# Attention phase of a hand-scheduled decoder kernel: the slot in the TensorE step timetable at which the previous head group's last probability-times-value block is issued

A Trainium2 kernel in raw Bass, reviewed for correctness before it was run.

## The reference

~~~python
import numpy as np
import jax
import jax.numpy as jnp
def _softmax(x, axis=-1):
    return jax.nn.softmax(x, axis=axis)
def _gelu(x):
    return jax.nn.gelu(x, approximate=True)
def _silu(x):
    return jax.nn.silu(x)
def _sigmoid(x):
    return jax.nn.sigmoid(x)
def _layernorm(x, axis=-1, eps=1e-05):
    m = jnp.mean(x, axis=axis, keepdims=True)
    v = jnp.var(x, axis=axis, keepdims=True)
    return (x - m) / jnp.sqrt(v + eps)
def _scatter_add(tgt, idx, src, axis=0):
    return tgt.at[idx].add(src)
def _segment_sum(src, seg, n):
    return jax.ops.segment_sum(src, seg, n)
kernel_name = 'mk_decoder_preln_d1_seqx_r2_550fe2'
def setup_inputs(seed: int=0):
    np.random.seed(seed)
    _w = jnp.asarray
    def _rec_inputs():
        import jax
        import jax.numpy as jnp
        _rk = jax.random.key(seed)
        x = -0.0002928 + 1 * jax.random.normal(jax.random.fold_in(_rk, 1), (16, 224, 512), jnp.float32)
        _lenS = 224 - jax.random.randint(jax.random.fold_in(_rk, 7), (16,), 0, max(1, 224 // 4) + 1, jnp.int32)
        _lenS2 = 750 - jax.random.randint(jax.random.fold_in(_rk, 8), (16,), 0, max(1, 750 // 4) + 1, jnp.int32)
        _ctx_512P = jax.random.normal(jax.random.fold_in(_rk, 11), (16, 16, 256), jnp.float32)
        _ctx_512c = jax.random.dirichlet(jax.random.fold_in(_rk, 511), 0.3 * jnp.ones((16,), jnp.float32), (16, 750))
        _ctx_512t = jnp.einsum('bsk,bkd->bsd', _ctx_512c, _ctx_512P)
        _ctx_512t = _ctx_512t * jax.lax.rsqrt(jnp.mean(jnp.square(_ctx_512t)) + 1e-12) * 0.953939
        ctx_512 = -0.000514642 + 1.00011 * (_ctx_512t + 0.3 * jax.random.normal(jax.random.fold_in(_rk, 611), (16, 750, 256), jnp.float32))
        return (x, ctx_512)
    x, ctx_512 = _rec_inputs()
    def _L0_attn_setup():
        import jax, jax.numpy as jnp
        import numpy as np
        D_MODEL = 512
        RANK = 128
        INIT_ALPHA = 0.5
        key = jax.random.key(seed)
        ks = jax.random.split(key, 12)
        D, R = (D_MODEL, RANK)
        s = 0.02
        return {'x': jax.random.normal(ks[0], (4, 1024, D), dtype=jnp.float32), 'Wq': jax.random.normal(ks[1], (D, D), dtype=jnp.float32) * s, 'Wk': jax.random.normal(ks[2], (D, D), dtype=jnp.float32) * s, 'Wo': jax.random.normal(ks[3], (D, D), dtype=jnp.float32) * s, 'U_b': jax.random.normal(ks[4], (D, R), dtype=jnp.float32) * s, 'V_b': jax.random.normal(ks[5], (D, R), dtype=jnp.float32) * s, 'W_b': jax.random.normal(ks[6], (D, R), dtype=jnp.float32) * s, 'bias_b': jnp.zeros((D,), dtype=jnp.float32), 'U_t': jax.random.normal(ks[7], (D, R), dtype=jnp.float32) * s, 'V_t': jax.random.normal(ks[8], (D, R), dtype=jnp.float32) * s, 'W_t': jax.random.normal(ks[9], (D, R), dtype=jnp.float32) * s, 'X_t': jax.random.normal(ks[10], (D, R), dtype=jnp.float32) * s, 'bias_t': jnp.zeros((D,), dtype=jnp.float32), 'alpha': jnp.asarray(INIT_ALPHA, dtype=jnp.float32)}
    _L0_attn_all = _L0_attn_setup()
    _L0_attn_in = {k: v for k, v in _L0_attn_all.items() if k in ('Wq', 'Wk', 'Wo', 'U_b', 'V_b', 'W_b', 'bias_b', 'U_t', 'V_t', 'W_t', 'X_t', 'bias_t', 'alpha')}
    del _L0_attn_all
    def _L0_xattn_setup():
        import jax, jax.numpy as jnp
        import numpy as np
        DIM = 512
        LATENT_DIM = 256
        NUM_HEADS = 16
        HEAD_DIM = DIM // NUM_HEADS
        SCALE = HEAD_DIM ** (-0.5)
        key = jax.random.key(seed)
        k1, k2, k3, k4, k5 = jax.random.split(key, 5)
        B, xN, zN = (2, 1024, 1024)
        x = jax.random.normal(k1, (B, xN, DIM), dtype=jnp.float32)
        z = jax.random.normal(k2, (B, zN, LATENT_DIM), dtype=jnp.float32)
        Wq = jax.random.normal(k3, (DIM, DIM), dtype=jnp.float32) * DIM ** (-0.5)
        Wkv = jax.random.normal(k4, (2 * DIM, LATENT_DIM), dtype=jnp.float32) * LATENT_DIM ** (-0.5)
        Wo = jax.random.normal(k5, (DIM, DIM), dtype=jnp.float32) * DIM ** (-0.5)
        return {'x': x, 'z': z, 'Wq': Wq, 'Wkv': Wkv, 'Wo': Wo}
    _L0_xattn_all = _L0_xattn_setup()
    _L0_xattn_in = {k: v for k, v in _L0_xattn_all.items() if k in ('Wq', 'Wkv', 'Wo')}
    del _L0_xattn_all
    def _L0_ffn_setup():
        import jax, jax.numpy as jnp
        import numpy as np
        B, S, D, E, H, K = (64, 1024, 512, 32, 2048, 8)
        key = jax.random.key(seed)
        k0, k1, k2, k3 = jax.random.split(key, 4)
        x = jax.random.normal(k0, (B, S, D), jnp.float32)
        gate_w = jax.random.normal(k1, (E, D), jnp.float32) * (1.0 / np.sqrt(D))
        gate_b = jnp.zeros((E,), jnp.float32)
        w1 = jax.random.normal(k2, (E, D + 1, H), jnp.float32) * (1.0 / np.sqrt(D + 1))
        w2 = jax.random.normal(k3, (E, H + 1, D), jnp.float32) * (1.0 / np.sqrt(H + 1))
        return {'x': x, 'gate_w': gate_w, 'gate_b': gate_b, 'w1': w1, 'w2': w2}
    _L0_ffn_all = _L0_ffn_setup()
    _L0_ffn_in = {k: v for k, v in _L0_ffn_all.items() if k in ('gate_w', 'gate_b', 'w1', 'w2')}
    del _L0_ffn_all
    return {'x': x, 'ctx_512': ctx_512, 'L0_attn_Wq': _L0_attn_in['Wq'], 'L0_attn_Wk': _L0_attn_in['Wk'], 'L0_attn_Wo': _L0_attn_in['Wo'], 'L0_attn_U_b': _L0_attn_in['U_b'], 'L0_attn_V_b': _L0_attn_in['V_b'], 'L0_attn_W_b': _L0_attn_in['W_b'], 'L0_attn_bias_b': _L0_attn_in['bias_b'], 'L0_attn_U_t': _L0_attn_in['U_t'], 'L0_attn_V_t': _L0_attn_in['V_t'], 'L0_attn_W_t': _L0_attn_in['W_t'], 'L0_attn_X_t': _L0_attn_in['X_t'], 'L0_attn_bias_t': _L0_attn_in['bias_t'], 'L0_attn_alpha': _L0_attn_in['alpha'], 'L0_xattn_Wq': _L0_xattn_in['Wq'], 'L0_xattn_Wkv': _L0_xattn_in['Wkv'], 'L0_xattn_Wo': _L0_xattn_in['Wo'], 'L0_ffn_gate_w': _L0_ffn_in['gate_w'], 'L0_ffn_gate_b': _L0_ffn_in['gate_b'], 'L0_ffn_w1': _L0_ffn_in['w1'], 'L0_ffn_w2': _L0_ffn_in['w2']}
def reference(x, ctx_512, L0_attn_Wq, L0_attn_Wk, L0_attn_Wo, L0_attn_U_b, L0_attn_V_b, L0_attn_W_b, L0_attn_bias_b, L0_attn_U_t, L0_attn_V_t, L0_attn_W_t, L0_attn_X_t, L0_attn_bias_t, L0_attn_alpha, L0_xattn_Wq, L0_xattn_Wkv, L0_xattn_Wo, L0_ffn_gate_w, L0_ffn_gate_b, L0_ffn_w1, L0_ffn_w2):
    import jax
    import jax.numpy as jnp
    def _L0_attn_ref(x, Wq, Wk, Wo, U_b, V_b, W_b, bias_b, U_t, V_t, W_t, X_t, bias_t, alpha):
        import jax, jax.numpy as jnp
        import numpy as np
        D_MODEL = 512
        RANK = 128
        INIT_ALPHA = 0.5
        B, T, D = x.shape
        Q = x @ Wq.T
        K = x @ Wk.T
        counts = jnp.arange(1, T + 1, dtype=x.dtype)[None, :, None]
        Z = jnp.cumsum(x, axis=1) / counts
        a_b = Q @ V_b
        c_b = jnp.cumsum(K @ W_b, axis=1)
        bil = a_b * c_b @ U_b.T
        a_t = Q @ V_t
        c_t = jnp.cumsum(K @ W_t, axis=1)
        z_t = Z @ X_t
        tri = a_t * z_t * c_t @ U_t.T
        out = (bil + alpha * tri) / counts + (bias_b + alpha * bias_t)
        return out @ Wo.T
    def _L0_xattn_ref(x, z, Wq, Wkv, Wo):
        import jax, jax.numpy as jnp
        import numpy as np
        DIM = 512
        LATENT_DIM = 256
        NUM_HEADS = 16
        HEAD_DIM = DIM // NUM_HEADS
        SCALE = HEAD_DIM ** (-0.5)
        B, xN, _ = x.shape
        _, zN, _ = z.shape
        Q = (x @ Wq.T).reshape(B, xN, NUM_HEADS, HEAD_DIM)
        KV = (z @ Wkv.T).reshape(B, zN, 2, NUM_HEADS, HEAD_DIM)
        K = KV[:, :, 0]
        V = KV[:, :, 1]
        attn = jnp.einsum('bqhd,bkhd->bhqk', Q, K) * SCALE
        attn = jax.nn.softmax(attn, axis=-1)
        O = jnp.einsum('bhqk,bkhd->bqhd', attn, V).reshape(B, xN, DIM)
        return O @ Wo.T
    def _L0_ffn_ref(x, gate_w, gate_b, w1, w2):
        import jax, jax.numpy as jnp
        import numpy as np
        B, S, D, E, H, K = (64, 1024, 512, 32, 2048, 8)
        b, s, d = x.shape
        logits = jnp.einsum('bsd,ed->bse', x, gate_w) + gate_b
        probs = jax.nn.softmax(logits, axis=-2)
        vals_t, idx_t = jax.lax.top_k(probs.transpose(0, 2, 1), K)
        vals = vals_t.transpose(0, 2, 1)
        idx = idx_t.transpose(0, 2, 1)
        flat_idx = idx.reshape(b, K * E)
        tok = jnp.take_along_axis(x, flat_idx[:, :, None], axis=1)
        tok = tok.reshape(b, K, E, d)
        merged = jnp.einsum('bked,bke->bed', tok, vals)
        ones = jnp.ones(merged.shape[:-1] + (1,), merged.dtype)
        h = jnp.einsum('bei,eih->beh', jnp.concatenate([merged, ones], -1), w1)
        h = jax.nn.gelu(h, approximate=False)
        o = jnp.einsum('bej,ejo->beo', jnp.concatenate([h, ones], -1), w2)
        out_tok = jnp.einsum('beo,bke->bkeo', o, vals).reshape(b, K * E, d)
        out = jnp.zeros_like(x).at[jnp.arange(b)[:, None], flat_idx].add(out_tok)
        return out
    x = x + _L0_attn_ref(_layernorm(x, axis=-1), L0_attn_Wq, L0_attn_Wk, L0_attn_Wo, L0_attn_U_b, L0_attn_V_b, L0_attn_W_b, L0_attn_bias_b, L0_attn_U_t, L0_attn_V_t, L0_attn_W_t, L0_attn_X_t, L0_attn_bias_t, L0_attn_alpha)
    x = x + _L0_xattn_ref(_layernorm(x, axis=-1), ctx_512, L0_xattn_Wq, L0_xattn_Wkv, L0_xattn_Wo)
    x = x + _L0_ffn_ref(_layernorm(x, axis=-1), L0_ffn_gate_w, L0_ffn_gate_b, L0_ffn_w1, L0_ffn_w2)
    return x
_drawn_inputs = setup_inputs
def setup_inputs(seed=0):
    import zlib
    import numpy as np
    out = dict(_drawn_inputs(seed))
    spreads = {'L0_attn_bias_b': (0.0, 0.8), 'L0_attn_bias_t': (0.0, 2.0), 'L0_ffn_gate_b': (0.0, 0.8)}
    factors = {'L0_attn_Wq': 8.0,
     'L0_attn_Wk': 8.0,
     'L0_attn_U_b': 8.0,
     'L0_attn_V_b': 8.0,
     'L0_attn_W_b': 8.0,
     'L0_attn_U_t': 8.0,
     'L0_attn_V_t': 8.0,
     'L0_attn_W_t': 8.0,
     'L0_attn_X_t': 8.0,
     'ctx_512': 4.086,
     'L0_xattn_Wq': 8.0,
     'L0_xattn_Wkv': 3.671,
     'L0_xattn_Wo': 3.692,
     'L0_ffn_gate_w': 8.0,
     'L0_ffn_w1': 8.0,
     'L0_ffn_w2': 8.0}
    for name, (base, spread) in spreads.items():
        noise = np.random.default_rng([zlib.crc32(name.encode()), seed]).standard_normal(out[name].shape)
        drawn = base * np.exp(spread * noise) if base else spread * noise
        out[name] = jnp.asarray(drawn.astype(out[name].dtype))
    for name, factor in factors.items():
        out[name] = (out[name] * factor).astype(out[name].dtype)
    return out
~~~

## The kernel before

This version passed the check below.

Parts that the change does not touch are left out, as marked.

~~~python
from contextlib import ExitStack
import concourse.bass as bass
from concourse import mybir
F32 = mybir.dt.float32
F32R = mybir.dt.float32r
ALU = mybir.AluOpType
ACT = mybir.ActivationFunctionType
AX = mybir.AxisListType
P = 128
BANK = 512
TOPK = 8
EPS = 1e-5
NEG = -3.0e38
TIMETABLE = (
    [(0, s, j) for s, j in ((1, "v4"), (2, "v5"), (3, "q3"), (4, "k3.0"), (5, "k3.1"), (6, "xt0"),
                            (7, "xt1"), (9, "pz"), (11, "out0"), (11, "out1"), (15, "pc"),
                            (15, "pa"))]
    + [(1, s, j) for s, j in ((4, "mix0"), (4, "mix1"), (5, "ct0"), (5, "ct1"), (5, "ct2"),
                              (7, "ct3"), (8, "yt0"), (9, "yt1"), (11, "q0"), (13, "k0.0"),
                              (13, "k0.1"))]
    + [(2, s, j) for s, j in ((0, "rt0"), (1, "rt1"), (3, "gate"), (8, "q1"), (10, "k1.0"),
                              (11, "k1.1"), (13, "wt0"), (14, "wt1"))]
    + [(3, s, j) for s, j in ((1, "merge"), (4, "mt"), (5, "q2"), (7, "k2.0"), (9, "k2.1"),
                              (10, "v0"), (11, "v1"), (13, "v2"), (15, "v3"))]
)
NEXT = {"xt0", "xt1", "pz", "pc", "pa", "mix0", "mix1", "yt0", "yt1", "ct0", "ct1", "ct2", "ct3",
        "q0", "k0.0", "k0.1", "q1", "k1.0", "k1.1", "q2", "k2.0", "k2.1", "v0", "v1", "v2", "v3"}
PAST = {"out0", "out1", "rt0", "rt1", "gate", "wt0", "wt1", "merge", "mt"}
ORDER = [j for _, _, j in TIMETABLE]
STEPS = 16
UNIT_AT = 1
PV_AT = {6: 0, 10: 1}
LAST_PV_AT = 1
SUM_AT = {6: 0, 10: 1, 14: 2}
TURN_AT = 11
ROWS_AT = 14
LATE_AT = 2
MAXIMA = ((3, 0, 3, 0, 0, 2, 2, 1, 2, 2, 1),
          (0, 2, 1, 0, 2, 1, 3, 2, 2, 2, 1),
          (3, 2, 0, 0, 0, 2, 2, 2, 1, 2, 2),
          (1, 3, 1, 0, 2, 3, 0, 0, 2, 2, 2))
def maxima_at(kt, s):
    done = sum(MAXIMA[kt][:s])
    return range(done, done + sum(MAXIMA[kt][s:s + 1]))
def build(nc, x, ctx_in, aWq, aWk, aWo, U_b, V_b, W_b, bias_b, U_t, V_t, W_t, X_t, bias_t, alpha,
          xWq, xWkv, xWo, gate_w, gate_b, w1, w2, out):
    B, T, D = x.shape
    _, S, DC = ctx_in.shape
    R = V_b.shape[1]
    E, _, H = w1.shape
    NH = 16
    HD = D // NH
    SCALE = float(HD) ** -0.5
    KD, KC = D // P, DC // P
    TT = T // 2
    SK = 125
    NK = S // SK
    SC = (0, 376, S)
    G = KD
    LAST = B - 1
    assert T == 224 and NK * SK == S and R == P and G == 4 and 4 * HD == P and E == 32
    PRO = ["ct0", "ct1", "ct2", "ct3", "k0.0", "k0.1", "xt0", "xt1", "pz", "pc", "pa", "k1.0",
           "k1.1", "mix0", "mix1", "v0", "v1", "k2.0", "k2.1", "yt0", "yt1", "q0", "q1", "q2", "v2",
           "v3"]
    PRO_SCORES = {"q1": range(0, 6), "q2": range(6, 11), "v2": range(11, 16)}
    assert set(PRO) == NEXT and PRO[-2:] == ORDER[-2:]
    SEQ = {"pro": PRO, "first": [j for j in ORDER if j not in PAST], "mid": ORDER,
           "last": [j for j in ORDER if j not in NEXT], "tail": [j for j in ORDER if j in PAST]}
    N_PRO, N_FIRST, N_MID = len(PRO), len(SEQ["first"]), len(ORDER)
    BASE = {"pro": 0, "first": N_PRO, "mid": N_PRO + N_FIRST - N_MID,
            "last": N_PRO + N_FIRST - N_MID + N_MID * LAST}
    BASE["tail"] = BASE["last"] + len(SEQ["last"])
    assert N_MID % 2 == 0
    def place(job, kind):
        return BASE[kind] + SEQ[kind].index(job)
    def number(job, kind, b):
        n = place(job, kind)
        return b * N_MID + n if kind == "mid" else n
    def batch_of(job, kind, b):
        return b + 1 if job in NEXT else b - 1 if job in PAST else b
    def before(job, kind, b):
        n = SEQ[kind].index(job)
        if n >= 2:
            p = SEQ[kind][n - 2]
            return p, batch_of(p, kind, b)
        if kind == "pro":
            return None
        if kind == "tail":
            p = SEQ["last"][n - 2]
            return p, batch_of(p, "last", b - 1)
        return PRO[n - 2], b
    es = ExitStack()
    with es:
        def sem(name):
            return es.enter_context(nc.semaphore(name))
        def sb(stack, name, shape, dt=F32):
            return stack.enter_context(nc.sbuf_tensor(name, shape, dt))
        bank = [es.enter_context(nc.psum_tensor(f"bank{i}", [P, BANK], F32)) for i in range(8)]
        router = nc.dram_tensor("router", [B, E, T], F32).ap()
        o_rows = nc.dram_tensor("o_rows", [B, E, D], F32).ap()
        ident = sb(es, "ident", [P, P])
        merged_T = sb(es, "merged_T", [P, KD, E, B])
        b1_rows = sb(es, "b1_rows", [P, BANK])
        b1_loaded = sem("b1_loaded")
        SLOTS = 8
        D1, H1 = KD * P, H
        HC = H // BANK
        HT = BANK // P
        chunk_in = [sem(f"chunk_in{i}") for i in range(SLOTS)]
        ones = sb(es, "ones", [P, T])
        small = sb(es, "small", [P, 3, 2])
        halves, minus, eps_tile = small[:, 0, :], small[:, 1, :], small[:, 2, :]
        relay = sb(es, "relay", [1, 8])
        bias_row = sb(es, "bias_row", [TT, D])
        wo_T = sb(es, "wo_T", [P, KD, D])
        gate_T = sb(es, "gate_T", [P, KD, E])
        gate_bias = sb(es, "gate_bias", [E, 1])
        home = ExitStack()
        filled = [0]
        top = nc.sbuf_bytes_remaining
        def inside(name, rows, shape, dt=F32):
            n = 4
            for d in shape:
                n *= d
            filled[0] += -(-n // 32) * 32
            return sb(home, name, [rows] + shape, dt)
        def end_slot():
            rest = -filled[0] % (8 * H) // 4
            if rest:
                inside(f"rest{filled[0] // (8 * H)}", P, [rest])
        in_q = inside("in_q", P, [KD, 2 * R])
        in_k = inside("in_k", P, [KD, 2 * R])
        in_z = inside("in_z", P, [KD, R])
        mix_out = inside("mix_out", P, [2, D])
        a_mix = inside("a_mix", P, [2, T])
        inv_col = inside("inv_col", TT, [2])
        end_slot()
        inv_count = inside("inv_count", P, [T])
        wq_T = inside("wq_T", P, [KD, D])
        wk_T = inside("wk_T", P, [KC, D])
        c_mix = inside("c_mix", P, [2, T])
        end_slot()
        x_in = inside("x_in", TT, [2, D])
        ctx_nat = inside("ctx_nat", SK, [NK, DC])
        ctx_T = inside("ctx_T", P, [KC, S])
        end_slot()
        wv_T = inside("wv_T", P, [KC, D])
        yT = inside("yT", P, [KD, T])
        z_mix = inside("z_mix", P, [T])
        k_hi = inside("k_hi", P, [S], F32R)
        k_lo = inside("k_lo", P, [S], F32R)
        q_hi = inside("q_hi", P, [T], F32R)
        q_lo = inside("q_lo", P, [T], F32R)
        end_slot()
        x_loaded = sem("x_loaded")
        ctx_loaded = sem("ctx_loaded")
        with ExitStack() as st:
            n_aq = sb(st, "n_aq", [P, KD, D])
            n_ak = sb(st, "n_ak", [P, KD, D])
            n_ao = sb(st, "n_ao", [P, KD, D])
            n_xq = sb(st, "n_xq", [P, KD, D])
            n_xo = sb(st, "n_xo", [P, KD, D])
            n_kv = sb(st, "n_kv", [P, 2 * KD, DC])
            vv = sb(st, "vv", [P, KD, 2 * R])
            ww = sb(st, "ww", [P, KD, 2 * R])
            uu = sb(st, "uu", [P, 2, KD, R])
            ao_T = sb(st, "ao_T", [P, KD, D])
            n_gate = sb(st, "n_gate", [E, D])
            bcol = sb(st, "bcol", [P, 2, KD])
            bmix = sb(st, "bmix", [P, KD])
            bwide = sb(st, "bwide", [P, KD, TT])
            al = sb(st, "al", [P, 1])
            s_iz = sem("s_iz")
            s_id = sem("s_id")
            s_full = sem("s_full")
            s_out = sem("s_out")
            s_one = sem("s_one")
            s_cnt = sem("s_cnt")
            s_bias = sem("s_bias")
            def rows(w):
                return w.rearrange("(k p) n -> p k n", p=P)
            loads = [("xq", n_xq[:], rows(xWq)), ("ao", n_ao[:], rows(aWo)),
                     ("xo", n_xo[:], rows(xWo)), ("kv", n_kv[:], rows(xWkv)),
                     ("gate", n_gate[:], gate_w), ("aq", n_aq[:], rows(aWq)),
                     ("vb", vv[:, :, 0:R], rows(V_b)), ("vt", vv[:, :, R:2 * R], rows(V_t)),
                     ("ak", n_ak[:], rows(aWk)), ("wb", ww[:, :, 0:R], rows(W_b)),
                     ("wt", ww[:, :, R:2 * R], rows(W_t)), ("ub", uu[:, 0], rows(U_b)),
                     ("ut", uu[:, 1], rows(U_t)), ("xt", in_z[:], rows(X_t)),
                     ("gb", gate_bias[:], gate_b.rearrange("(p o) -> p o", o=1)),
                     ("bb", bcol[:, 0, :], bias_b.rearrange("(k p) -> p k", p=P)),
                     ("bt", bcol[:, 1, :], bias_t.rearrange("(k p) -> p k", p=P)),
                     ("al", al[:], alpha.to_broadcast((P, 1)))]
            loaded = {name: sem(f"loaded_{name}") for name, _, _ in loads}
            flips = []
            needs = {}
            for name, src, dst in (("xq", n_xq, wq_T), ("ao", n_ao, ao_T), ("xo", n_xo, wo_T)):
                needs[len(flips)] = name
                for i in range(KD):
                    flips.append([(src[:, o, i * P:(i + 1) * P], dst[:, i, :]) for o in range(KD)])
            needs[len(flips)] = "kv"
            for h, dst in ((0, wk_T), (1, wv_T)):
                for i in range(KC):
                    flips.append([(n_kv[:, h * KD + o, i * P:(i + 1) * P], dst[:, i, :])
                                  for o in range(KD)])
            NF = len(flips)
            N_SETUP = NF + 1 + 2 * KD + 2 + 1 + 1
            with nc.Block() as block:
                @block.sync
                def _(sp):
                    for name, dst, src in loads:
                        with nc.allow_non_contiguous_dma("bias columns"):
                            sp.dma_start(dst, src).then_inc(loaded[name], 16)
                    sp.dma_start(x_in[:], x[0, :, :].rearrange("(p t) d -> p t d", p=TT)
# ... lines 214 to 435 left out
        OUT = {"xt0": (xt_ready, 2, 0), "xt1": (xt_ready, 2, 1), "pz": (scanned, 3, 0),
# ... lines 437 to 478 left out
        with nc.Block() as block:
# ... lines 480 to 973 left out
                                    router_top(b - 1)
                                if (kt, s) == (2, 8):
                                    router_weight(b - 1)
                            if s == LATE_AT + 1:
                                if kt:
                                    normalise(b, kt - 1)
                                elif kind != "first":
                                    normalise(b - 1, G - 1)
                batches(dve, step)
            @block.tensor
            def _(pe):
                def fill(job, kind, b):
                    bb = batch_of(job, kind, b)
                    ps = bank_of(job, kind)
                    s, per, i = OUT[job]
                    prev = before(job, kind, b)
                    if prev:
                        wait_out(pe, *prev)
                    if job[:2] in ("xt", "yt", "rt"):
                        src = xr if job[0] == "r" else xh
                        if job[:2] == "xt":
                            pe.wait_ge(xh_ready, bb * 4 + 2)
                        elif job[:2] == "yt":
                            pe.wait_ge(xh_ready, bb * 4 + 4)
                        else:
                            pe.wait_ge(xr_ready, bb * 2 + 2)
                        for kk in range(2):
                            for t in range(2):
                                kd = 2 * i + kk
                                last = nc.tensor.transpose(
                                    tokens(ps[:, kk * T:(kk + 1) * T], t),
                                    src[:, t, kd * P:(kd + 1) * P], ident[0:TT, 0:TT])
                    elif job[:2] == "ct":
                        kc, half = i % 2, i // 2
                        pe.wait_ge(ctx_loaded, bb * 16 + 16)
                        for k in range(3):
                            last = nc.tensor.transpose(
                                ps[:, k * SK:(k + 1) * SK],
                                ctx_nat[:, half * 3 + k, kc * P:(kc + 1) * P], ident[0:SK, 0:SK])
                    elif job in ("pa", "pc", "pz"):
                        w = {"pa": in_q, "pc": in_k, "pz": in_z}[job]
                        pe.wait_ge(xt_ready, bb * 2 + 2)
                        for g in range(1 if job == "pz" else 2):
                            for kd in range(KD):
                                last = nc.tensor.matmul(ps[:, g * T:(g + 1) * T],
                                                        w[:, kd, g * R:(g + 1) * R], xT[:, kd, :],
                                                        start=(kd == 0), stop=(kd == KD - 1))
                    elif job[:3] == "mix":
                        pe.wait_ge(scanned, bb * 3 + 3)
                        for g in range(2):
                            last = nc.tensor.matmul(ps[0:TT, :], tokens(g_mix[:, g, :], i),
                                                    mix_out[:, g, :], start=(g == 0), stop=(g == 1))
                    elif job[0] == "q":
                        pe.wait_ge(yt_ready, bb * 2 + 2)
                        for kd in range(KD):
                            last = nc.tensor.matmul(ps[:, 0:T], wq_T[:, kd, i * P:(i + 1) * P],
                                                    yT[:, kd, :], start=(kd == 0),
                                                    stop=(kd == KD - 1))
                    elif job[0] == "k":
                        kt, c = i // 2, i % 2
                        pe.wait_ge(ctx_ready, bb * 4 + 4)
                        for kc in range(KC):
                            last = nc.tensor.matmul(ps[:, 0:SC[c + 1] - SC[c]],
                                                    wk_T[:, kc, kt * P:(kt + 1) * P],
                                                    ctx_T[:, kc, chunk(c)], start=(kc == 0),
                                                    stop=(kc == KC - 1))
                    elif job[0] == "v":
                        pe.wait_ge(ctx_ready, bb * 4 + 4)
                        for kc in range(KC):
                            last = nc.tensor.matmul(ps[0:SK, :], ctx_T[:, kc, i * SK:(i + 1) * SK],
                                                    wv_T[:, kc, :], start=(kc == 0),
                                                    stop=(kc == KC - 1))
                    elif job[:3] == "out":
                        pe.wait_ge(o_ready, bb * 4 + 4)
                        for kt in range(G):
                            last = nc.tensor.matmul(ps[0:TT, :], tokens(o_T[:, kt, :], i),
                                                    wo_T[:, kt, :], start=(kt == 0),
                                                    stop=(kt == G - 1))
                    elif job == "gate":
                        pe.wait_ge(rt_ready, bb * 2 + 2)
                        for kd in range(KD):
                            last = nc.tensor.matmul(ps[0:E, 0:T], gate_T[:, kd, :], rT[:, kd, :],
                                                    start=(kd == 0), stop=(kd == KD - 1))
                    elif job[:2] == "wt":
                        pe.wait_ge(weight_ready, bb + 1)
                        last = nc.tensor.transpose(ps[0:TT, 0:P], tokens(weight[:], i),
                                                   ident[:])
                    elif job == "merge":
                        pe.wait_ge(wt_ready, bb * 2 + 2)
                        for t in range(2):
                            for k in range(KD):
                                last = nc.tensor.matmul(
                                    ps[k * E:(k + 1) * E, 0:P], weight_T[:, t, :],
                                    xr[:, t, :].rearrange("n (p k) -> n k p", k=KD)[:, k, :],
                                    start=(t == 0), stop=(t == 1))
                    elif job == "mt":
                        pe.wait_ge(merged_ready, bb + 1)
                        last = nc.tensor.transpose(ps[:, 0:P], merged[:], ident[:])
                    last.then_inc(work_full, 1)
                def scores(b, kt, n):
                    j, t, c = n // 4, n // 2 % 2, n % 2
                    slot = kt
                    if n == 0:
                        pe.wait_ge(q_stacked[slot], b * 192 + 192)
                        pe.wait_ge(k_stacked[slot], b * 192 + 192)
                        if not (isint(b) and b == 0 and kt == 0):
                            pe.wait_ge(max_ready, b * 4 + kt)
                    elif n >= 3:
                        pe.wait_ge(s_drained, (b * 4 + kt) * 16 + (n - 2))
                    nc.tensor.matmul(bank[2 + n % 3][0:TT, 0:SC[c + 1] - SC[c]],
                                     q_st[slot][0:3 * HD, j, t * TT:(t + 1) * TT],
                                     k_st[slot][0:3 * HD, j, chunk(c)],
                                     start=True, stop=True).then_inc(s_full1, 1)
                def turn_max(b, kt):
                    pe.wait_ge(q_max_ready, b * 4 + (kt + 1))
                    nc.tensor.transpose(bank[2][0:8, 0:TT], q_max[:], ident[0:TT, 0:TT]
                                        ).then_inc(s_full1, 1)
                def scores_T(b, kt, u):
                    c, j = u // 4, u % 4
                    slot = kt
                    if u == 0:
                        pe.wait_ge(max_stacked[slot], b * 32 + 32)
                        if isint(b) and b == 0:
                            pe.wait_ge(constants, 1 + G)
                    if not (isint(b) and b == 0 and kt == 0 and u < 2):
                        pe.wait_ge(probs_ready, (b * 4 + kt) * 12 + (u - 1))
                    for kk in range(2):
                        k = 2 * c + kk
                        last = nc.tensor.matmul(bank[5 + u % 2][0:SK, kk * T:(kk + 1) * T],
                                                k_st[slot][:, j, k * SK:(k + 1) * SK],
                                                q_st[slot][:, j, :], start=True, stop=True)
                    last.then_inc(scores_ready, 1)
                def values(b, kt, c):
                    p = probs[(3 * kt + c) % 2]
                    if c == 0:
                        if not (isint(b) and b == 0 and kt == 0):
                            pe.wait_ge(o_ready, b * 4 + kt)
                    if kt == 0:
                        pe.wait_ge(v_ready, b * NK + 2 * (c + 1))
                    pe.wait_ge(probs_ready, (b * 4 + kt) * 12 + (4 * c + 4))
                    for kk in range(2):
                        for j in range(4):
                            col = kt * P + j * HD
                            last = nc.tensor.matmul(bank[7][j * HD:(j + 1) * HD, 0:T],
                                                    v[:, 2 * c + kk, col:col + HD],
                                                    p[:, j, kk * T:(kk + 1) * T],
                                                    start=(c == 0 and kk == 0),
                                                    stop=(c == 2 and kk == 1))
                    last.then_inc(pv_done, 1)
                def denominators(b, kt):
                    pe.wait_ge(keys_summed, (b * 4 + kt) * 3 + 3)
                    for j in range(4):
                        last = nc.tensor.matmul(bank[7][j * HD:(j + 1) * HD, T:2 * T],
                                                ones[0:SK, 0:HD], psum_keys[:, j, :],
                                                start=True, stop=True)
                    last.then_inc(den_done, 1)
                def last_values(kind, b, kt):
                    if kt:
                        values(b, kt - 1, 2)
                    elif kind != "first":
                        values(b - 1, G - 1, 2)
                def step(kind, b):
                    if kind in ("pro", "tail"):
                        if kind == "tail":
                            values(b - 1, G - 1, 2)
                            denominators(b - 1, G - 1)
                        for job in SEQ[kind]:
                            fill(job, kind, b)
                            if kind == "pro":
                                for n in PRO_SCORES.get(job, ()):
                                    scores(0, 0, n)
                                if job == "v2":
                                    turn_max(0, 0)
                        return
                    for kt in range(4):
                        nb, nk = (b, kt + 1) if kt < 3 else (b + 1, 0)
                        more = not (kt == 3 and kind == "last")
                        for s in range(STEPS):
                            if s == TURN_AT + 1 and more:
                                turn_max(nb, nk)
                            if s == LAST_PV_AT:
                                last_values(kind, b, kt)
                            if more:
                                for n in maxima_at(kt, s)[:1]:
                                    scores(nb, nk, n)
                            for job in jobs_at(kind, kt, s):
                                fill(job, kind, b)
                            if 0 <= s - UNIT_AT < 12:
                                scores_T(b, kt, s - UNIT_AT)
                            if more:
                                for n in maxima_at(kt, s)[1:]:
                                    scores(nb, nk, n)
                            if s == LATE_AT:
                                if kt:
                                    denominators(b, kt - 1)
                                elif kind != "first":
                                    denominators(b - 1, G - 1)
                            if s in PV_AT:
                                values(b, kt, PV_AT[s])
                batches(pe, step)
        lay.close()
        tok = sb(es, "tok", [P, 2, KD, 32])
        hid = sb(es, "hid", [P, 2, BANK])
        hid_T = sb(es, "hid_T", [P, 2, HT, P])
        b1_T = sb(es, "b1_T", [P, HT, HC, E])
        b2_row = sb(es, "b2_row", [B, 2, D])
        adder = sb(es, "adder", [P, 32])
        o_sb = sb(es, "o_sb", [P, 2, D])
        o_fin = sb(es, "o_fin", [B, 2, D])
        RW = 4
        GB = B // RW
        o_in = sb(es, "o_in", [P, GB, D])
        LEAD = [r * T % P for r in range(RW)]
        picks = sb(es, "picks", [P, GB, LEAD[1] + T + 64])
        b1_flipped = sem("b1_flipped")
        b1_ready = sem("b1_ready")
        cleared = sem("cleared")
        adder_ready = sem("adder_ready")
        b2_loaded = [sem(f"b2_loaded{i}") for i in range(2)]
        tok_ready = sem("tok_ready")
        h_full = sem("h_full")
        h_out = sem("h_out")
        ht_full = sem("ht_full")
        ht_biased = sem("ht_biased")
        ht_ready = sem("ht_ready")
        o_full = sem("o_full")
        o_copied = sem("o_copied")
        o_summed = sem("o_summed")
        o_out = sem("o_out")
        o_stored = sem("o_stored")
        picks_loaded = sem("picks_loaded")
        o_loaded = sem("o_loaded")
        fin_loaded = [sem(f"fin_loaded{g}") for g in range(GB)]
        scat_begun = sem("scat_begun")
        scat_full = sem("scat_full")
        fin_ready = sem("fin_ready")
        fin_stored = sem("fin_stored")
        NT = B * T // P
        PER = 2 * H // D
        rows_out = out.rearrange("b t d -> (b t) d").rearrange("(k p) d -> p k d", p=P)
        def fin(k):
            return ring[:, k // PER, k % PER * D:(k % PER + 1) * D]
        CYCLE = RW * T // P
        TURN = [0, 2, 4, 6, 1, 3, 5]
        def drained(k):
            return k // CYCLE * CYCLE + TURN.index(k % CYCLE) + 1
        def tile_at(n):
            return n // CYCLE * CYCLE + TURN[n % CYCLE]
        with nc.Block() as block:
            @block.sync
            def _(sp):
                def weights(i, e2, first, qs=range(4)):
                    e = i * 2 + e2
                    for q in qs if not first else ():
                        slot = e2 * 4 + q
                        if q < 2:
                            sp.wait_ge(h_full, i * 2 + (e2 - 1))
                        else:
                            sp.wait_ge(o_full, i * 2 + (e2 - 1))
                        load_chunk(sp, e, q, slot)
                    if 3 not in qs:
                        return
                    if not first:
                        sp.wait_ge(o_out, i * 2 + (e2 - 1))
                    sp.dma_start(b2_row[:, e2, :],
                                 w2[bass.ds(e, 1), H1, :].to_broadcast([B, D])
                                 ).then_inc(b2_loaded[e2], 16)
                weights(0, 0, True)
                weights(0, 1, True)
                sp.wait_ge(cleared, 2)
                for r in range(RW):
                    sp.dma_start(picks[r * E:(r + 1) * E, :, LEAD[r]:LEAD[r] + T],
                                 router.rearrange("(g r) e t -> r e g t", r=RW)[r]
                                 ).then_inc(picks_loaded, 16)
                with sp.Fori(1, E // 2 - 1) as i:
                    weights(i, 0, False)
                    weights(i, 1, False)
                end = E // 2 - 1
                weights(end, 0, False)
                weights(end, 1, False, (0, 1))
                def read_back(r, e0, e1):
                    sp.dma_start(o_in[r * E + e0:r * E + e1, :, :],
                                 o_rows.rearrange("(g r) e n -> r e g n", r=RW)[r, e0:e1, :, :]
                                 ).then_inc(o_loaded, 16)
                sp.wait_ge(o_stored, 16 * (E - 4))
                for r in range(RW):
                    read_back(r, 0, E // 2)
                for g in range(-(-NT // PER)):
                    sp.wait_ge(h_full if g < 2 else o_full, E - 1)
                    n = min(PER, NT - g * PER)
                    sp.dma_start(ring[:, g, 0:n * D].rearrange("p (k d) -> p k d", d=D),
                                 rows_out[:, g * PER:g * PER + n, :]).then_inc(fin_loaded[g], 16)
                weights(end, 1, False, (2, 3))
                sp.wait_ge(o_stored, 16 * (E - 1))
                for r in range(RW):
                    read_back(r, E // 2, E - 1)
                sp.wait_ge(o_out, E)
                for g in range(GB):
                    sp.dma_start(o_in[E - 1:P:E, g, :], o_fin[g * RW:(g + 1) * RW, 1, :]
                                 ).then_inc(o_loaded, 16)
            @block.gpsimd
            def _(pool):
                nc.gpsimd.memset(tok[:], 0.0).then_inc(cleared, 1)
                nc.gpsimd.memset(picks[:], 0.0).then_inc(cleared, 1)
                def keep_rows(i, e2):
                    e = i * 2 + e2
                    pool.wait_ge(o_out, i * 2 + (e2 + 1))
                    pool.dma_start(o_rows[:, bass.ds(e, 1), :].rearrange("b o n -> b (o n)"),
                                   o_fin[:, e2, :]).then_inc(o_stored, 16)
                with pool.Fori(0, E // 2 - 1) as i:
                    keep_rows(i, 0)
                    keep_rows(i, 1)
                keep_rows(E // 2 - 1, 0)
                pool.wait_ge(o_stored, 16 * (E - 1))
            @block.scalar
            def _(act):
                def hidden(i, e2, first):
                    e = i * 2 + e2
                    act.wait_ge(h_full, e + 1)
                    if not first:
                        act.wait_ge(ht_full, e - 1)
                    nc.scalar.copy(hid[:, e2, :], bank[e2][:]).then_inc(h_out, 1)
                    act.wait_ge(ht_biased, e + 1)
                    if not first:
                        act.wait_ge(o_full, e - 1)
                    nc.scalar.activation(hid_T[:, e2].rearrange("p t m -> p (t m)"),
                                         bank[2 + e2][:], ACT.Gelu).then_inc(ht_ready, 1)
                    act.wait_ge(o_full, e + 1)
                    if not first:
                        act.wait_ge(o_summed, e - 1)
                    nc.scalar.copy(o_sb[:, e2, :], bank[5 + e2][:]).then_inc(o_copied, 1)
                hidden(0, 0, True)
                hidden(0, 1, True)
                with act.Fori(1, E // 2) as i:
                    hidden(i, 0, False)
                    hidden(i, 1, False)
                for n in range(NT):
                    k = tile_at(n)
                    act.wait_ge(fin_ready, n + 1)
                    act.dma_start(rows_out[:, k, :], fin(k)).then_inc(fin_stored, 16)
                act.wait_ge(fin_stored, 16 * NT)
            @block.vector
            def _(dve):
                for c in range(HC):
                    part = slice(c * 32, (c + 1) * 32)
                    nc.vector.tensor_copy(adder[part, :], ident[part, part]
                                          ).then_inc(adder_ready, 1)
                dve.wait_ge(b1_flipped, 1)
                nc.vector.tensor_copy(b1_T[:].rearrange("p t c e -> p (t c e)"), bank[4][:]
                                      ).then_inc(b1_ready, 1)
                dve.wait_ge(cleared, 1)
                def take(i, e2, first):
                    e = i * 2 + e2
                    if not first:
                        dve.wait_ge(h_full, e - 1)
                    nc.vector.tensor_copy(tok[:, e2, :, 0:B],
                                          merged_T[:, :, bass.ds(e, 1), :].rearrange(
                                              "p k o b -> p (k o) b")).then_inc(tok_ready, 1)
                def add_biases(i, e2, first):
                    e = i * 2 + e2
                    dve.wait_ge(ht_full, e + 1)
                    if first and e2 == 0:
                        dve.wait_ge(b1_ready, 1)
                    for t in range(HT):
                        ps = bank[2 + e2][:, t * P:(t + 1) * P].rearrange("p (c m) -> p c m", c=HC)
                        last = nc.vector.tensor_tensor(
                            ps, ps, b1_T[:, t, :, bass.ds(e, 1)].to_broadcast([P, HC, 32]),
                            ALU.add)
                    last.then_inc(ht_biased, 1)
                def row_out(i, e2, first):
                    e = i * 2 + e2
                    dve.wait_ge(o_summed, e + 1)
                    dve.wait_ge(b2_loaded[e2], i * 16 + 16)
                    if not first:
# ... lines 1348 to 1457 left out
_INS = ["x", "ctx_512", "L0_attn_Wq", "L0_attn_Wk", "L0_attn_Wo", "L0_attn_U_b", "L0_attn_V_b",
# ... lines 1459 to 1461 left out
def kernel(**inputs):
# ... lines 1463 to 1467 left out
    for name in _INS:
# ... lines 1469 to 1472 left out
        args.append(nc.dram_tensor(f"in_{name}", a.shape, mybir.dt.from_np(a.dtype),
                                   kind="ExternalInput").ap())
    args.append(nc.dram_tensor("out_0", inputs["x"].shape, F32, kind="ExternalOutput").ap())
# ... lines 1476 to 1479 left out
~~~

## The change

The value matmuls for the last third of the keys of head group kt-1 need the last exponentials of that group, so issuing them early in the next group makes TensorE wait. The change drops the separate `LAST_PV_AT` slot and issues `last_values` at `LATE_AT`, just before `denominators`. By then `scores_T` for unit 1 has already waited for the same probabilities, so TensorE can do score and projection work first. Each value block and denominator is still computed once, in the same accumulation order in bank 7.

~~~diff
--- before.py
+++ after.py
@@ -29,9 +29,8 @@
 ORDER = [j for _, _, j in TIMETABLE]
 STEPS = 16
 UNIT_AT = 1
 PV_AT = {6: 0, 10: 1}
-LAST_PV_AT = 1
 SUM_AT = {6: 0, 10: 1, 14: 2}
 TURN_AT = 11
 ROWS_AT = 14
 LATE_AT = 2
@@ -1150,10 +1149,8 @@
                         more = not (kt == 3 and kind == "last")
                         for s in range(STEPS):
                             if s == TURN_AT + 1 and more:
                                 turn_max(nb, nk)
-                            if s == LAST_PV_AT:
-                                last_values(kind, b, kt)
                             if more:
                                 for n in maxima_at(kt, s)[:1]:
                                     scores(nb, nk, n)
                             for job in jobs_at(kind, kt, s):
@@ -1163,8 +1160,9 @@
                             if more:
                                 for n in maxima_at(kt, s)[1:]:
                                     scores(nb, nk, n)
                             if s == LATE_AT:
+                                last_values(kind, b, kt)
                                 if kt:
                                     denominators(b, kt - 1)
                                 elif kind != "first":
                                     denominators(b - 1, G - 1)
~~~

## The check

The check is the build for the chip, then a run in the instruction-level simulator with its race detector on. The run must end, and the outputs must be finite and agree with the reference within bounds. The ways it can end:

A. it passes
B. a data race: two accesses to the same memory (SBUF, PSUM or DRAM) that nothing orders, a PSUM bank conflict among them
C. a semaphore race: a wait that different increments can meet, or an increment or clear that is not ordered with a wait and can change what the wait sees
D. deadlock or hang: instructions wait on each other for ever, whether the build finds the cycle, the simulator stops, or the run times out
E. NaN or inf turns up in an output or on the way
F. wrong values: finite, but they differ from the reference by more than the check allows
G. a read of memory that was never written or still holds another tile's data, or an access out of bounds
H. the build refuses the kernel: no space, an operand or instruction that the hardware rules do not allow, or a check of the builder such as low-precision accumulation
I. the chip stops the program with an error

## The review, before the run

**What moved.** Before, `last_values` ran at step 1, ahead of that step's jobs. Now it runs at step 2, after the jobs and `scores_T` of steps 1 and 2. On TensorE it therefore passes behind any job at steps 1 and 2. These are `v4` (0,1), `v5` (0,2), `rt1` (2,1) and `merge` (3,1).

**Least trusted place: `v` at kt = 0.** In "mid" and "last", `last_values` at kt = 0 is `values(b - 1, G - 1, 2)`. It reads `v[:, 2 * c + kk, col:col + HD]` with c = 2, so chunks 4 and 5 of batch b-1, columns 384 to 511. `v` carries no batch index or parity, so one copy serves all batches.

`v4` and `v5` are in neither `NEXT` nor `PAST`, so `batch_of` gives batch b. Their drains overwrite exactly chunks 4 and 5, all 512 columns.

- Old TensorE order: `values(b-1,3,2)`, `v4`, `v5`. Matmuls complete in program order (the Trainium skill, "TensorE: Matmul & The Clock Gate"), so `work_full` from `v4` also proved the old chunks had been read.
- New order: `v4`, `scores_T(b,0,0)`, score n=3, `v5`, `scores_T(b,0,1)`, scores n=4 and 5, then `values(b-1,3,2)`. `work_full` now fires before the read, and the drain may write `v[:, 4]` and `v[:, 5]` while TensorE has yet to read them.

The rest of the timetable shows the same order, reads before the overwriting jobs. `v0` and `v1` (3,10 and 3,11) follow `values(b,3,0)` at step 6. `v2` and `v3` (3,13 and 3,15) follow `values(b,3,1)` at step 10.

**Could another wait order it?**
- A `pv_done` wait in the `v` drain would close the hazard. The drain code is not shown, and the old order made such a wait unnecessary.
- In the other direction, besides its operands `fill` waits only for the drain of the job two places earlier. `v5` waits for `v3`, and `q3`, which waits for `v4`, comes at step 3, after the read.
- `scores_T(b,0,1)` waits for `probs_ready` of 48b, meaning the previous batch's exponentials.
- The scores at step 2 wait for `s_drained` of 1 to 3 past the base, for maxima fed at step 0. Neither wait covers the drain of `v5`.

The write of `v[:, 5]` and the value matmul's read are thus unordered, first at b = 1. If the drain wins, batch b-1 group 3 multiplies its last 250 keys' probabilities by batch b's V. The result is finite but wrong.

**Checked and found safe.**
- The "first" pass skips kt = 0, and "tail" still issues `values` before its jobs.
- `pv_done` and `den_done` increments are unchanged in number and order.
- Bank 7: `values` with c = 2 finishes the accumulation before `denominators` writes columns T to 2T with `start=True`. The next group's `values` with c = 0 comes at step 6, behind `o_ready`.
- `probs`: group kt with c = 0 writes the buffer of (kt-1, c = 1), not that of (kt-1, c = 2). Unit 4, the first to need the latter, has its scores issued at step 5, after the moved read.
- Visible waits form no cycle: `values` needs 12 units of the previous group, which `scores_T(b,kt,1)` has just waited for.
- `normalise` at step 3 still follows both results.
- Jobs appear to use banks 0 and 1, scores 2 to 4, `scores_T` 5 and 6. `rt1` and `merge` touch nothing that `values` reads.
- No shape, dtype, allocation or initialisation changes.

**Chances.** A 7%, B 80%, C 1%, D 3%, E 0.5%, F 7%, G 0.5%, H 0.5%, I 0.5%. With the race detector on, the unordered accesses to `v` should be reported before outputs are compared.

Forecast: B.

## The result

The version failed with a data race.

~~~text
RaceCondition: Single-core race (core 0)
READ(v) without proper synchronization with prior op WRITE(v) which is Activation instruction #143, but this READ is only synchronized with Activation instructions through #142.
Prior Instruction I-1506 : ACT TensorCopy wait:S[work_full]>=R[Activation_tmp_1503] out=[dt.float32@v_set+2048:[[3072, 125], [1, 512]]] in=[dt.float32@bank1_set:[[512, 125], [1, 512]]]  update:S[v_ready]++1
Current Instruction I-4300 :  PE Matmult wait:S[probs_ready]>=R[PE_tmp_4297] out=[dt.float32@bank7_set:[[512, 32], [1, 224]]] in=[dt.float32@probs1_set:[[1792, 125], [1, 224]], dt.float32@v_set+2432:[[3072, 125], [1, 32]]] start_tensor_calc=False stop_tensor_calc=False tile_size=(128, 32) tile_position=(0, 0) 
~~~

## The repair

A later version passed the same check. Against the failing version:

~~~diff
--- before.py
+++ after.py
@@ -6,19 +6,19 @@
 ALU = mybir.AluOpType
 ACT = mybir.ActivationFunctionType
 AX = mybir.AxisListType
 P = 128
 BANK = 512
 TOPK = 8
 EPS = 1e-5
 NEG = -3.0e38
 TIMETABLE = (
-    [(0, s, j) for s, j in ((1, "v4"), (2, "v5"), (3, "q3"), (4, "k3.0"), (5, "k3.1"), (6, "xt0"),
+    [(0, s, j) for s, j in ((1, "q3"), (3, "v4"), (3, "v5"), (4, "k3.0"), (5, "k3.1"), (6, "xt0"),
                             (7, "xt1"), (9, "pz"), (11, "out0"), (11, "out1"), (15, "pc"),
                             (15, "pa"))]
     + [(1, s, j) for s, j in ((4, "mix0"), (4, "mix1"), (5, "ct0"), (5, "ct1"), (5, "ct2"),
                               (7, "ct3"), (8, "yt0"), (9, "yt1"), (11, "q0"), (13, "k0.0"),
                               (13, "k0.1"))]
     + [(2, s, j) for s, j in ((0, "rt0"), (1, "rt1"), (3, "gate"), (8, "q1"), (10, "k1.0"),
                               (11, "k1.1"), (13, "wt0"), (14, "wt1"))]
     + [(3, s, j) for s, j in ((1, "merge"), (4, "mt"), (5, "q2"), (7, "k2.0"), (9, "k2.1"),
                               (10, "v0"), (11, "v1"), (13, "v2"), (15, "v3"))]
~~~

## Why

**The lines that cause it.** The change deletes the slot at step 1, ahead of that step's jobs, and adds `last_values(kind, b, kt)` under `if s == LATE_AT:`, at the end of step 2. The timetable keeps `(1, "v4"), (2, "v5")` in group 0. For kt = 0 in "mid" and "last" the moved call is `values(b - 1, G - 1, 2)`. It reads `v[:, 2 * c + kk, col:col + HD]`, which is chunks 4 and 5 of the previous batch. `v4` and `v5` are in neither `NEXT` nor `PAST`, so they produce the current batch. Their results go into the same chunks, because `v` has no batch index.

**Reading the message.** A row of `v` is 3072 elements, six chunks of 512.
- The write goes to `v_set+2048`, which is chunk 4 (4 × 512), all 512 columns, from `bank1_set`, followed by `v_ready`. That is the drain of `v4`.
- The read is at `v_set+2432`, which is 2048 + 384. That is chunk 4, columns from 384, so kt = 3, j = 0 and kk = 0.
- The moving operand is `probs1_set`, and (3·3 + 2) % 2 = 1. Both flags are False, as c = 2 with kk = 0 gives.

**Order of events on TensorE.** `v4` is issued at step 1 and raises `work_full`, so the drain may start. Then come `scores_T(b,0,0)`, score 3, `v5`, `scores_T(b,0,1)`, scores 4 and 5, and only then the read. The read's own `probs_ready` threshold is ((b-1)·4 + 3)·12 + 12 = 48b. `scores_T(b,0,1)` has already waited for 48b, so this wait adds nothing. The read is known to come after Activation instruction 142, and the drain is 143. The tool lists the write as the prior operation. The drain therefore did not hold back for the value matmuls, and the read stood to get the new batch's values.

Before the change the same two instructions were ordered without any wait placed for that purpose. The reads preceded `v4` on TensorE, and the drain waited for `work_full` of `v4`.

**The repair.** It places `v4` and `v5` at step 3 of group 0, after `last_values` at step 2. TensorE then issues the old reads before `v4`, and its matmuls complete in program order. The drain's wait on `work_full` again proves that those reads are over. This is a cure: it restores a real order from reader to writer, and the value block keeps its late slot. The next reader of the new chunks, `values(b, 0, 2)`, comes at step 2 of group 1 and still has its `v_ready` wait.

Moving `q3` to step 1 is not what removes the race. `q3` does not write `v`. The move gives step 1 a job and changes which earlier drain each of the three jobs waits for. Leaving `q3` at step 3 behind `v4` and `v5` should order the read equally well (not run).

**What is not settled.** The report stops at chunk 4. Chunk 5 stands under the same reasoning, but no tool line shows it. The message names no batch; by the code the earliest possible one is b = 1. What Activation instruction 142 is cannot be told, since the drain code is left out. A wait on `pv_done` before the `v4` and `v5` drains would be another way (not run); its effect on the Activation engine's order cannot be judged here.

## On a chip

It could do harm on a chip: the previous batch's last 250 keys in head group 3 could be weighted with the current batch's V rows, which would give finite wrong output, with nothing in the code shown to flag it. This rests on the code, where both batches share one `v`, and on the Trainium skill, "Trainium Architecture — The Big Picture", which says engines run in parallel and unsynchronised access to the same memory is a real hazard. Whether the drain wins on silicon was not run.

## The review in hindsight

The review was right, and the deciding step was to list the jobs that the moved call now passes. It then asked which of them write what the call reads: "one copy serves all batches", with `v4` and `v5` draining into chunks 4 and 5. Comparing the old order, where `work_full` from `v4` also meant the reads were over, with the new one gave the missing edge. It also closed the waits in between with numbers, such as `probs_ready` at 48b.

There is one small flaw. After naming both chunks, it narrowed its conclusion to "The write of `v[:, 5]` and the value matmul's read are thus unordered", and the wait analysis closes by naming only the drain of `v5`, although its own bullet on `q3` shows that the `fill` wait for the drain of `v4` comes after the read. The tool reported chunk 4, the drain of `v4`. `v4` is issued a step before `v5`, so its `work_full` comes earlier and leaves its drain more time before the read.

It rightly held open a `pv_done` wait in the unseen drain code. The run shows that no such wait orders the two.

## What to carry to other kernels

In a hand-scheduled kernel, an instruction's place on its engine can be the only thing that orders its reads before another engine's overwrite. When a read moves later, list every instruction it passes. For each, ask whether its completion signal releases a write to a buffer the moved instruction still reads, above all a buffer with a single copy for all trips. A wait on another operand does not by itself give that order: here the read's `probs_ready` wait was already met and said nothing about the new batch's drains of `v4` and `v5`.
